# A change to a kernel

A Trainium2 kernel in raw Bass. Each change is traced through the code before it is run; then its result is given, and at the end why.

## The inputs

The reference program's inputs, by name, type and shape:

~~~text
x: float32 [32, 64, 256]
ctx_512: float32 [32, 64, 64]
L0_attn_conv_w: float32 [256, 1, 4]
L0_attn_conv_b: float32 [256]
L0_attn_x_proj_w: float32 [160, 256]
L0_attn_dt_proj_w: float32 [256, 128]
L0_attn_dt_proj_b: float32 [256]
L0_attn_A_log: float32 [256, 16]
L0_attn_D_param: float32 [256]
L0_xattn_Wq: float32 [2048, 256]
L0_xattn_w_kc_q: float32 [16, 128, 192]
L0_xattn_w_kc_kv: float32 [16, 128, 64]
L0_xattn_W_qr: float32 [16, 192, 64]
L0_xattn_W_kr: float32 [16, 64, 64]
L0_xattn_Wo: float32 [256, 2048]
L0_ffn_gate_w: float32 [8, 256]
L0_ffn_w1: float32 [8, 256, 176]
L0_ffn_w2: float32 [8, 176, 256]
L0_ffn_w3: float32 [8, 256, 176]
L0_ffn_sw1: float32 [256, 176]
L0_ffn_sw2: float32 [176, 256]
L0_ffn_sw3: float32 [256, 176]
~~~

## The kernel

This version passes the check below. Parts that the changes do not touch are left out, as marked.

~~~python
import numpy as np
import concourse.bass as bass
import concourse.mybir as mybir
from contextlib import ExitStack
P = 128
D = 256
KD = D // P
T_ALL, SEQ = 2048, 64
GT = 512
NG = T_ALL // GT
TT = GT // P
NB = GT // SEQ
# ... lines 13 to 15 left out
HP = H // 2
QT = 2 * DQ // P
E, HID = 8, 176
MT = -(-((E + 1) * HID) // P)
RING, RING2 = 2, 3
WIDE = KD * QT * P
SLOT3 = 3
# ... lines 23 to 30 left out
assert len(UNITS) == HP + 1 + MT and sum(UNITS) == NS
def pool_adds(g):
    return FIRST_ADDS if isinstance(g, int) and g == 0 else POOL_ADDS
def states(step, ahead):
    first = sum(UNITS[:step])
    return range(first, first + UNITS[step]) if ahead else range(0)
LN_PARTS = (1, 1, 2)
def ln_var(k):
    return 2 * TT // LN_PARTS[k] + 2
def ln_out(k):
    return 3 * TT // LN_PARTS[k] + 6
CONV_N = KD * TAPS
SPLITS = HP + MT
SP_M, SP_DT, SP_N = 1, 12, 13
SMALL = 1 / 64
SPLIT_N = 4
UNIT_N = 4
TAIL_YT, TAIL_X1, TAIL_N = 2, 4, 4
KV_N = 5
# ... lines 50 to 56 stand in the diff
POOL_ADDS = (1, 2)
DOWN_LAG = 7
GATE_N = 29
FFN_N = 2
def before(g, per, s, depth):
    return g * per + max(0, s + 1 - depth)
CREDIT = {"sync": {"out_done": 16},
          "tensor": dict.fromkeys(["pe_hu", "pe_ctx", "pe_sc", "pe_w2", "pe_qp", "pe_at", "pe_comb",
                                   "pe_qb"], 1),
          "scalar": dict.fromkeys(["act_g", "act_hq", "act_b", "act_c"], 1),
          "gpsimd": dict.fromkeys(["pool_at", "pool_act", "pool_hc", "kv"], 1),
          "vector": dict.fromkeys(["x2_ready", "ffn", "unit", "tail", "y_add"], 1)}
CREDIT_OF = {name: c for names in CREDIT.values() for name, c in names.items()}
class Sems(dict):
    def at(self, name, n):
        return self[name], n + CREDIT_OF.get(name, 0)
class Steps:
    def __init__(self, eng, s, name, per):
        self.eng, self.s, self.name, self.per, self.k, self.base = eng, s, name, per, 0, 0
    def start(self, round_):
        assert self.k in (0, self.per), (self.k, self.per)
# ... lines 78 to 82 left out
    def at(self, k):
        return self.s.at(self.name, self.base + k)
# ... lines 85 to 87 left out
def build(nc, a, out):
# ... lines 89 to 91 left out
    with ctx:
        def sb(name, shape, dt=f32):
            return ctx.enter_context(nc.sbuf_tensor(name, shape, dt))
        def sem(name):
            return ctx.enter_context(nc.semaphore(name))
        ident = sb("ident", [P, P])
        sel_bc = sb("sel_bc", [96, 2 * NS, P], bf16)
        sel_comb = sb("sel_comb", [96, MT, P], bf16)
        rope_q = sb("rope_q", [P, 2, QT, SEQ])
        rope_k = sb("rope_k", [P, 2, DC])
        conv_w = sb("conv_w", [P, KD, TAPS])
        vecs = sb("vecs", [P, 3, KD])
        conv_b, dt_b, d_par = vecs[:, 0, :], vecs[:, 1, :], vecs[:, 2, :]
        a_neg = sb("a_neg", [P, KD, NS])
        xp_dt = sb("xp_dt", [P, KD, RANK])
        xp_bc = sb("xp_bc", [P, KD, 96])
        dtw = sb("dtw", [RANK, D])
        gate_w = sb("gate_w", [P, KD, E])
        gate_hi, gate_lo = sb("gate_hi", [P, KD, E], f32r), sb("gate_lo", [P, KD, E], f32r)
        prio = sb("prio", [P, E])
        minus_half = sb("minus_half", [P, TT])
        n_mat = sb("n_mat", [P, HP, 2, 4, DC])
        u_mat = sb("u_mat", [P, HP, D])
# ... lines 115 to 120 stand in the diff
        x1 = sb("x1", [P, TT, D])
        x2 = sb("x2", [P, TT, D])
        ln_stats = [sb(f"ln_stats{k}", [P, TT, 6]) for k in range(3)]
        ln_mv = [sb(f"ln_mv{k}", [P, TT, 2]) for k in range(3)]
        ln_s = [sb(f"ln_s{k}", [P, 3, TT]) for k in range(3)]
        conv_in = sb("conv_in", [P, KD, NB, SEQ + TAPS - 1])
        xc = sb("xc", [P, KD, GT])
        dt_ = sb("dt", [P, KD, GT])
        u = sb("u", [P, KD, GT])
        da = sb("da", [P, 2, KD, GT])
        v = sb("v", [P, KD, GT])
        h = sb("h", [P, SLOTS, KD, GT])
        y = sb("y", [P, KD, GT])
        b_sb = sb("b_sb", [P, 2, GT])
        c_sb = sb("c_sb", [P, 2, GT])
        bc_parts = sb("bc_parts", [96, GT], bf16)
        xn1 = v[:, :, :].rearrange("p k t -> p (k t)").rearrange("p (t d) -> p t d", t=TT)
        acc = v
# ... lines 139 to 153 left out
        at = [0]
        def part(n, start=None):
            if start is not None:
# ... lines 157 to 159 left out
            assert at[0] <= REGION, at[0]
# ... lines 161 to 174 left out
        sm_s = sb("sm_s", [P, 3, NB])
        act_h = part(MT * GT, 0).rearrange("p (m n) -> p m n", m=MT)
        th_f = part(2 * GT).rearrange("p (k n) -> p k n", k=2)
        xn3 = region[:, 0:TT * D].rearrange("p (t d) -> p t d", t=TT)
        gw = part(2 * GT).rearrange("p (k n) -> p k n", k=2)
        gt = [sb(f"gt{k}", [P, TT, E]) for k in range(7)]
        g_s = sb("g_s", [P, 8, TT])
        g_bf = sb("g_bf", [P, 2, TT, E], bf16)
        comb = sb("comb", [P, TT, 96])
        comb_t = sb("comb_t", [96, GT], bf16)
        bank = [ctx.enter_context(nc.psum_tensor(f"bank{i}", [P, GT], f32)) for i in range(8)]
        dtc_ps, bc_ps = bank[0], bank[1]
        q_ps, r2, r3 = [bank[3], bank[4], bank[5]], bank[6], bank[7]
        x3_ps = [bank[5], bank[6]]
        w2_ps = [bank[2], bank[6]]
        x1_ps = tail_ps = [bank[0], bank[1]]
        z_ps = [bank[2], bank[0]]
        def hu_ps(use):
# ... lines 193 to 199 stand in the diff
            tail pe_yt pe_x2t act_hq
            kv pe_kv act_kb pe_qb prod_done pe_qp act_qp pe_sc softmax act_ex pool_at pe_at act_at pe_ctx
            act_ctx pe_wo x2_ready pe_x3t act_x3t pe_logit act_ge gate pe_comb act_comb pe_hu pe_g act_tf
            ffn act_g pool_act pe_w2 pe_prep1 pe_prep2 pe_prep3 prep2_out prep3_out""".split()
        s = Sems((n, sem(n)) for n in names)
        def split_of(n):
            slot = n % SLOT3
            if n < HP:
                return [w_hl[:, slot, i, :].rearrange("p (k c) -> p k c", k=KD) for i in range(2)]
            return [w_hl[:, slot, i, 0:2 * KD * P].rearrange("p (w k c) -> p w k c", w=2, k=KD) for i in range(2)]
        def fold_view(hd, i):
            view = split_of(hd // 2)[i]
            return view[:, :, (hd % 2) * DQ:(hd % 2 + 1) * DQ]
        def w_bytes(n):
            return WIDE if n < HP else 2 * KD * P
        def loads_of(g, n):
            slot = n % SLOT3
            return f"ld_w_{slot}", (g * len(range(slot, SPLITS, SLOT3)) + n // SLOT3 + 1) * 16
# ... lines 218 to 220 left out
        def _(sp):
            for name, c in CREDIT["sync"].items():
                sp.sem_inc(s[name], c)
            def load(name, dst, src):
                sp.dma_start(dst, src).then_inc(s[name], 16)
            def load_x(g):
                sp.wait_ge(*s.at("tail", g * TAIL_N))
                load("ld_x", x_raw[:, :, :], a["x"][bass.ds(g * GT, GT), :].rearrange("(n p) d -> p n d", p=P))
            def load_ctx(g):
                sp.wait_ge(*s.at("kv", g * KV_N))
                src = a["ctx"][bass.ds(g * GT, GT), :].rearrange("(b l) d -> l b d", l=SEQ)
                for dup in range(2):
                    load("ld_c", kr[dup * SEQ:(dup + 1) * SEQ, :, :], src)
            def load_w2(g, m):
                sp.wait_ge(*s.at("pe_w2", before(g, MT, m, RING2)))
                load(f"ld_w2_{m % RING2}", w2[:, m % RING2], a["w2"][m])
            def load_w13(m):
# ... lines 238 to 250 stand in the diff
                elif n >= SLOT3:
# ... lines 252 to 262 stand in the diff
                        load_w2(g, m - DOWN_LAG)
                for m in range(MT - DOWN_LAG, MT):
                    load_w2(g, m)
                    if ahead and m == MT - DOWN_LAG + RING2 - 1:
                        for n in range(SLOT3):
                            load_split(g + 1, n)
            load_x(0)
            load("ld_ident", ident[:, :], a["ident"])
            load("ld_mix", conv_w[:, :, :], a["conv_w"])
            load("ld_mix", vecs[:, :, :], a["vecs"])
            load("ld_mix", a_neg[:, :, :], a["a_log"])
            load("ld_mix", xp_dt[:, :, :], a["xp_dt"])
            load("ld_mix", xp_bc[:, :, :], a["xp_bc"])
            load("ld_mix", dtw[:, :], a["dtw"])
            load("ld_mix", sel_bc[:, :, :], a["sel_bc"])
            load("ld_const", rope_k[:, :, :], a["rope_k"])
            load("ld_const", rope_q[:, :, :, :], a["rope_q"])
            load("ld_const", sel_comb[:, :, :], a["sel_comb"])
            load("ld_const", gate_w[:, :, :], a["gate_w"])
            load("ld_const", prio[:, :], a["prio"])
            load_ctx(0)
            load("ld_prep1", wq_in, a["wq"])
            load("ld_prep1", wkq_in, a["wkq"])
# ... lines 286 to 292 stand in the diff
            load("ld_prep2", wkv_in, a["wkv"])
# ... lines 294 to 305 stand in the diff
            def store(g):
# ... lines 307 to 322 stand in the diff
            for name, c in CREDIT["gpsimd"].items():
                pool.sem_inc(s[name], c)
            for k, (t, val) in enumerate([
                    (conv_in[:, :, :, 0:TAPS - 1], 0.0),
                    (minus_half[:, :], -0.5),
                    (bd[0:SEQ, :, SEQ:], 0.0), (bd[SEQ:, :, 0:SEQ], 0.0),
                    (da[:, :, :, 0:GT:SEQ], 0.0),
                    (n_mat[:, :, :, 1:3, :], 0.0),
                    (comb[:, :, :], 0.0)]):
                nc.gpsimd.memset(t, val).then_inc(s["mem_set"], 1)
                pool.wait_ge(*s.at("mem_set", k + 1))
            nc.gpsimd.memset(comb[:, :, E:E + 1], 0.5).then_inc(s["mem_set"], 1)
            pool.wait_ge(*s.at("mem_set", 8))
            def rstd(k, g):
                dve_sem, pool_sem = LN_SEM[k]
                for part_ in range(LN_PARTS[k]):
                    ts = slice(part_ * TT // LN_PARTS[k], (part_ + 1) * TT // LN_PARTS[k])
# ... lines 340 to 388 left out
            rstd(1, 0)
            rstd(0, 1)
            def body(g, ahead, further):
                for p in range(HP):
                    norm(g, p)
                    for n in states(p, ahead):
                        unit(g + 1, n)
                rstd(2, g)
                for n in states(HP, ahead):
                    unit(g + 1, n)
                if ahead:
                    rope_keys(g + 1)
                for m in range(MT):
                    ffn_tile(g, m)
                    for n in states(HP + 1 + m, ahead):
                        unit(g + 1, n)
                if ahead:
# ... lines 406 to 415 stand in the diff
                act.sem_inc(s[name], c)
            def evict(dst, src, name):
                nc.scalar.activation(dst, src, ACT.Copy).then_inc(s[name], 1)
            act.wait_ge(*s.at("ld_mix", 7 * 16))
            nc.scalar.activation(a_neg[:, :, :], a_neg[:, :, :], ACT.Exp).then_inc(s["a_ready"], 1)
            def front_conv_in(g):
                act.wait_ge(*s.at("pe_x1t", g + 1))
                for k in range(KD):
                    evict(conv_in[:, k, :, TAPS - 1:], x1_ps[k][:, :].rearrange("p (b t) -> p b t", b=NB),
                          "act_conv_in")
            def front_tanh(g):
                act.wait_ge(*s.at("conv", (g + 1) * CONV_N))
                nc.scalar.activation(th_c, acc[:, :, :], ACT.Tanh).then_inc(s["act_tanh"], 1)
            def front_proj(g):
                act.wait_ge(*s.at("pe_proj", 2 * g + 1))
                evict(dt_raw, dtc_ps[:, :], "act_dt_raw")
                act.wait_ge(*s.at("pe_proj", 2 * g + 2))
                evict(bc_hi, bc_ps[0:96, :], "act_bc_hi")
                evict(bc_parts[0:32, :], bc_ps[0:32, :], "act_bc_part")
            def front_z(g):
                act.wait_ge(*s.at("pe_z", g + 1))
                for k in range(KD):
                    nc.scalar.activation(zs[:, k, :], z_ps[k][:, :], ACT.Identity,
                                         bias=dt_b[:, k:k + 1]).then_inc(s["act_z"], 1)
# ... lines 440 to 451 left out
            def take_b(g, n):
                act.wait_ge(*s.at("pe_b", g * NS + n + 1))
                act.wait_ge(*s.at("unit", before(g, NS, n, 2) * UNIT_N))
                evict(b_sb[:, n % 2, :], bc_ps[:, :], "act_b")
            def take_c(g, n):
                act.wait_ge(*s.at("pe_c", g * NS + n + 1))
                act.wait_ge(*s.at("pool_hc", before(g, NS, n, 2)))
                evict(c_sb[:, n % 2, :], dtc_ps[:, :], "act_c")
# ... lines 460 to 463 left out
            def tail_hq(g):
                act.wait_ge(*s.at("pe_x2t", g + 1))
                act.wait_ge(*s.at("pe_hu", g * MT))
                for k in range(KD):
                    evict(x_hi[:, k, :], tail_ps[k][:, :], "act_hq")
            def keys(g):
                act.wait_ge(*s.at("pe_kv", g + 1))
                act.wait_ge(*s.at("pe_sc", g * HP))
                for k, b in enumerate((q_ps[1], r3)):
                    evict(kb[:, 4 * k:4 * k + 4, :], b[:, :].rearrange("p (b c) -> p b c", c=P), "act_kb")
            def pair_qp(g, p):
# ... lines 475 to 477 left out
                evict(qp, r2[:, :], "act_qp")
            def pair_at(g, p):
# ... lines 480 to 482 left out
                evict(at_t, r3[:, :].rearrange("p (b s) -> p b s", b=NBP), "act_at")
# ... lines 484 to 491 left out
            def pair_ctx(g, p):
# ... lines 493 to 496 left out
                evict(ctx_t[:, p, :], r3[:, :], "act_ctx")
            def ffn_tile(g, m):
                n = g * MT + m
                act.wait_ge(*s.at("pe_hu", n + 1))
                act.wait_ge(*s.at("pool_act", before(g, MT, m, 2)))
                nc.scalar.activation(th_f[:, m % 2, :], hu_ps(2 * m)[:, :], ACT.Tanh,
                                     scale=0.5).then_inc(s["act_tf"], 1)
            def ffn_gate(g, m):
                n = g * MT + m
                act.wait_ge(*s.at("pe_g", n + 1))
                act.wait_ge(*s.at("pool_act", before(g, MT, m, 2)))
                evict(gw[:, m % 2, :], r3[:, :], "act_g")
            act.wait_ge(*s.at("ld_ident", 16))
            nc.scalar.mul(minus_id[:, :], ident[:, :], -1.0).then_inc(s["minus_ready"], 1)
            act.wait_ge(*s.at("a_ready", 1))
            nc.scalar.mul(a_neg[:, :, :], a_neg[:, :, :], -1.0).then_inc(s["a_ready"], 1)
            act.wait_ge(*s.at("a_ready", 2))
            front_conv_in(0)
            front_tanh(0)
# ... lines 516 to 540 stand in the diff
                    src = bank[3 + 2 * c + p % 2][:, 0:4 * DC].rearrange("p (b d) -> p b d", b=4)
                    evict(n_mat[:, p, c, 0:4:3, :], src[:, 0:4:3, :], "prep2_out")
                    for b, rows in ((1, slice(0, SEQ)), (2, slice(SEQ, P))):
                        evict(n_mat[rows, p, c, b, :], src[rows, b, :], "prep2_out")
                act.wait_ge(*s.at("pe_prep3", p + 1))
                evict(u_mat[:, p, :], bank[7][:, 0:D], "prep3_out")
            act.wait_ge(*s.at("ld_const", 80))
            evict(gate_hi[:, :, :], gate_w[:, :, :], "gate_split")
# ... lines 549 to 569 stand in the diff
                if ahead:
                    front_conv_in(g + 1)
                for p in range(HP):
                    now = states(p, ahead)
                    pair_qp(g, p)
                    if ahead and p == 0:
                        front_tanh(g + 1)
                    if ahead and p == 1:
                        front_z(g + 1)
                    for n in now[:1]:
                        take_b(g + 1, n)
                    if p:
                        pair_at(g, p - 1)
                    for n in now[:1]:
                        take_c(g + 1, n)
# ... lines 585 to 590 stand in the diff
                        take_b(g + 1, n)
                    if p:
                        pair_ctx(g, p - 1)
                    for n in now[1:]:
                        take_c(g + 1, n)
                        decay(g + 1, n)
                    if ahead and p == 0:
                        front_proj(g + 1)
                pair_at(g, HP - 1)
                pair_ctx(g, HP - 1)
                for n in states(HP, ahead):
                    fetch(g + 1, n)
                for j in range(2):
                    act.wait_ge(*s.at("pe_x3t", 2 * g + j + 1))
                    evict(x_hi[:, :, j * GT // 2:(j + 1) * GT // 2],
                          x3_ps[j][:, :].rearrange("p (k n) -> p k n", k=KD), "act_x3t")
                act.wait_ge(*s.at("pe_logit", g + 1))
                nc.scalar.activation(gt[0][:, :, :], r3[:, 0:TT * E].rearrange("p (t e) -> p t e", e=E),
                                     ACT.Exp, scale=-1.0).then_inc(s["act_ge"], 1)
                for m in range(MT):
                    now = states(HP + 1 + m, ahead)
                    if m == 1:
                        act.wait_ge(*s.at("pe_comb", g + 1))
                        evict(comb_t[:, :], r3[0:96, :], "act_comb")
                        ffn_gate(g, 0)
                    for n in now:
                        take_b(g + 1, n)
                    ffn_tile(g, m)
                    if m >= 2:
                        ffn_gate(g, m - 1)
                    for n in now:
                        take_c(g + 1, n)
                        decay(g + 1, n)
                ffn_gate(g, MT - 1)
# ... lines 625 to 633 stand in the diff
                dve.sem_inc(s[name], c)
            V = nc.vector
            ln = [Steps(dve, s, LN_SEM[k][0], ln_out(k)) for k in range(3)]
            def layernorm(k, g, x, xn, part_=0, meanwhile=None):
                st, mv, w = ln_stats[k], ln_mv[k], ln_s[k]
                n = g * LN_PARTS[k] + part_
                tiles = range(part_ * TT // LN_PARTS[k], (part_ + 1) * TT // LN_PARTS[k])
                ts = slice(tiles[0], tiles[-1] + 1)
                step = ln[k].start(n)
                for t in tiles:
                    step.mark(V.bn_stats(st[:, t, :], x[:, t, :]))
                dve.wait_ge(*step.at(len(tiles)))
                step.mark(V.memset(w[:, 2, ts], 0.0))
                for t in tiles:
                    step.mark(V.bn_aggr(mv[:, t, :], st[:, t, :]))
                dve.wait_ge(*step.at(2 * len(tiles) + 1))
                step.mark(V.tensor_scalar(w[:, 0, ts], mv[:, ts, 1], EPS, None, ALU.add))
                if meanwhile:
# ... lines 652 to 692 left out
            def front_abs(g):
                soft.start(g)
                dve.wait_ge(*s.at("act_z", (g + 1) * KD))
# ... lines 696 to 864 left out
            def body(g, ahead, further):
                products(g, 0)
                if ahead:
                    front_conv(g + 1)
                for p in range(HP):
                    softmax_max(g, p)
                    if ahead and p == 0:
                        front_silu(g + 1)
                    if p + 1 < HP:
                        products(g, p + 1)
                    softmax_inv(g, p)
                    for step in FRONT[p] if ahead else ():
                        front[step](g + 1)
                    for n in states(p, ahead):
                        unit(g + 1, n)
                dve.wait_ge(*s.at("out_done", g * 16))
                for j in range(2):
                    dve.wait_ge(*s.at("pe_wo", 2 * g + j + 1))
                    V.tensor_tensor(x2[:, 2 * j:2 * j + 2, :], x1[:, 2 * j:2 * j + 2, :],
                                    q_ps[j][:, :].rearrange("p (t d) -> p t d", t=2),
                                    ALU.add).then_inc(s["x2_ready"], 1)
                    dve.wait_ge(*s.at("x2_ready", g * 4 + j + 1))
                    layernorm(2, g, x2, xn3, j, (lambda: x3_lo(g, 0)) if j else None)
                for n in states(HP, ahead):
                    unit(g + 1, n)
                x3_lo(g, 1)
                route(g)
                route_parts(g)
                ffn_tile(g, 0)
                for m in range(MT):
                    if m:
                        ffn_tile(g, m)
                    for n in states(HP + 1 + m, ahead):
                        unit(g + 1, n)
                if ahead:
                    tail(g + 1)
                    if further:
                        front_ln(g + 2, lambda: hq_lo(g + 1))
                    else:
                        hq_lo(g + 1)
                dve.wait_ge(*s.at("pe_w2", (g + 1) * MT))
# ... lines 906 to 915 stand in the diff
                pe.sem_inc(s[name], c)
            mm = nc.tensor.matmul
            def group(b, pairs, name=None):
                for i_, (l, r) in enumerate(pairs):
                    last = mm(b, l, r, start=i_ == 0, stop=i_ == len(pairs) - 1)
                if name:
                    last.then_inc(s[name], 1)
            def passes(hi, lo, k, cols=slice(0, GT)):
                return [(hi, x_hi[:, k, cols]), (hi, x_lo[:, k, cols]), (lo, x_hi[:, k, cols])]
            def to_channels(xn, banks, name, tiles=range(TT)):
                for k in range(KD):
                    for t in tiles:
                        last = nc.tensor.transpose(banks[k][:, t * P:(t + 1) * P], xn[:, t, k * P:(k + 1) * P],
                                                   ident[:, :])
                last.then_inc(s[name], 1)
            def front_x1t(g, wait_lo):
                pe.wait_ge(*s.at("ln1", (g + 1) * ln_out(0)))
# ... lines 933 to 951 left out
            def send_c(g, n):
                if n == 0:
                    pe.wait_ge(*s.at("act_z", (g + 1) * KD))
# ... lines 955 to 975 left out
            def query(g, p):
# ... lines 977 to 980 left out
                lo, hi = split_of(p)
# ... lines 982 to 989 left out
            def latent_query(g, p):
# ... lines 991 to 997 left out
                for i_, (t, c) in enumerate(todo):
                    for hd in range(2):
                        blk, tile = (t, t) if hd == 0 else (2 + t, 1 + t)
                        last = mm(r2[hd * DC:(hd + 1) * DC, :], n_mat[:, p, c, blk, :], prod[:, tile, c, :],
                                  start=i_ == 0, stop=i_ == len(todo) - 1)
                last.then_inc(s["pe_qp"], 1)
            def scores(g, p):
# ... lines 1005 to 1008 left out
                for bp in range(NBP):
                    for o in range(2):
                        b = 2 * bp + o
                        last = mm(r2[o * SEQ:(o + 1) * SEQ, bp * P:(bp + 1) * P], qp[:, b * SEQ:(b + 1) * SEQ],
# ... lines 1013 to 1023 left out
            def context(g, p):
                n = g * HP + p
                pe.wait_ge(*s.at("act_at", n + 1))
                for b in range(NB):
                    last = mm(r3[:, b * SEQ:(b + 1) * SEQ], bd[:, b, :],
# ... lines 1029 to 1031 left out
            def project(g, p, j):
# ... lines 1033 to 1035 left out
                for t in (2 * j, 2 * j + 1):
                    last = mm(q_ps[j][:, (t % 2) * D:(t % 2 + 1) * D], ctx_t[:, p, t * P:(t + 1) * P],
# ... lines 1038 to 1041 left out
            def half_up(g, m, w, j):
                use = 2 * m + w
                pe.wait_ge(*s.at(*loads_of(g, HP + m)))
                lo, hi = split_of(HP + m)
# ... lines 1046 to 1050 left out
                for i_, (l, x) in enumerate(pairs):
                    last = mm(hu_ps(use)[:, cols], l, x, start=(j, i_) == (0, 0),
# ... lines 1053 to 1055 left out
            def ffn_up(g, m, w, ahead):
                use = 2 * m + w
                pe.wait_ge(*s.at(*loads_of(g, HP + m)))
                lo, hi = split_of(HP + m)
                if use < 5:
                    pe.wait_ge(*s.at("x3_lo", 2 * g + 2))
                    if ahead:
                        pe.wait_ge(*s.at("act_z", (g + 2) * KD))
# ... lines 1064 to 1076 left out
            def logits(g, j):
                pe.wait_ge(*s.at("x3_lo", 2 * g + j + 1))
                pe.wait_ge(*s.at("act_ctx", (g + 1) * HP))
                for t in (2 * j, 2 * j + 1):
                    pairs = [pair for k in range(KD)
                             for pair in passes(gate_hi[:, k, :], gate_lo[:, k, :], k, slice(t * P, (t + 1) * P))]
                    for i_, (w, x) in enumerate(pairs):
                        last = mm(r3[:, t * E:(t + 1) * E], x, w, start=(t, i_) == (0, 0),
# ... lines 1085 to 1094 left out
            def ffn_down(g, m, ahead):
                n = g * MT + m
                pe.wait_ge(*s.at("pool_act", n + 1))
                slot = m % RING2
                pe.wait_ge(*s.at(f"ld_w2_{slot}", (g * len(range(slot, MT, RING2)) + m // RING2 + 1) * 16))
                if m == 0:
                    pe.wait_ge(*s.at("ffn", (g * MT + 2) * FFN_N + 1))
                for t in range(TT):
                    last = mm(w2_ps[t // 2][:, (t % 2) * D:(t % 2 + 1) * D], act_h[:, m, t * P:(t + 1) * P],
                              w2[:, slot, :], start=m == 0 and t % 2 == 0, stop=m == MT - 1, skip_group_check=True)
                last.then_inc(s["pe_w2"], 1)
            pe.wait_ge(*s.at("ld_ident", 16))
            front_x1t(0, False)
            pe.wait_ge(*s.at("ld_const", 80))
            pe.wait_ge(*s.at("ld_mix", 7 * 16))
            front_proj(0)
            front_z(0)
            def fold_query(hd):
                if hd >= 2:
                    pe.wait_ge(*s.at("fold_lo", hd - 1))
                for k in range(KD):
                    last = mm(bank[3 + hd % 2][:, k * DQ:(k + 1) * DQ], wq_in[:, hd, k * P:(k + 1) * P],
                              wkq_in[:, hd, :], start=k == 0, stop=False, skip_group_check=True)
                last.then_inc(s["pe_prep1"], 1)
            def fold_rest(hd):
                pe.wait_ge(*s.at("fold_hi", hd + 1))
                mm(bank[3 + hd % 2][:, 0:KD * DQ].rearrange("p (k c) -> p k c", k=KD), minus_id[:, :],
                   fold_view(hd, 1), start=False, stop=True, skip_group_check=True).then_inc(s["pe_fold"], 1)
            def w13_whole(m):
                pe.wait_ge(*s.at(f"ld_w13_{m % RING}", (m // RING + 1) * 16))
                if m:
                    pe.wait_ge(*s.at("w13_lo", m))
                mm(bank[2][:, :], ident[:, :], w13[:, m % RING].rearrange("p w k c -> p (w k c)"), start=True,
# ... lines 1128 to 1134 stand in the diff
                if p >= 2:
                    pe.wait_ge(*s.at("prep2_out", (p - 1) * 6))
                for c in range(2):
                    rows = slice(c * R, (c + 1) * R)
                    wqr = wqr_in[rows, 2 * p:2 * p + 2, :].rearrange("p h q -> p (h q)")
                    for blk, (tile, hd) in enumerate(((0, 0), (1, 0), (1, 1), (2, 1))):
                        last = mm(bank[3 + 2 * c + p % 2][:, blk * DC:(blk + 1) * DC],
                                  wqr[:, tile * P:(tile + 1) * P], wkr_in[rows, 2 * p + hd, :],
                                  start=blk == 0, stop=blk == 3, skip_group_check=True)
                last.then_inc(s["pe_prep2"], 1)
                if p >= 1:
                    pe.wait_ge(*s.at("prep3_out", p))
                for hd in range(2):
                    last = mm(bank[7][hd * DC:(hd + 1) * DC, 0:D], wkv_in[:, 2 * p + hd, :],
                              wo_in[:, 2 * p + hd, :], start=True, stop=True)
                last.then_inc(s["pe_prep3"], 1)
            send_b(0, 0)
            send_c(0, 0)
# ... lines 1153 to 1169 stand in the diff
                    fold_pair(n - NS // 2)
                if n + 1 < NS:
                    send_b(0, n + 1)
                    send_c(0, n + 1)
            tail_yt(0)
            tail_x2t(0)
            pe.wait_ge(*s.at("gate_split", 2))
            pe.wait_ge(*s.at("prep2_out", HP * 6))
            pe.wait_ge(*s.at("prep3_out", HP))
            keys(0)
            def body(g, ahead):
                query(g, 0)
                if ahead:
                    front_x1t(g + 1, True)
                for p in range(HP):
                    now = states(p, ahead)
                    latent_query(g, p)
                    if ahead and p == 1:
# ... lines 1188 to 1193 stand in the diff
                    for n in now[:1]:
                        send_c(g + 1, n)
                    if p + 1 < HP:
                        query(g, p + 1)
                    for n in now[1:]:
                        send_b(g + 1, n)
                    if p:
                        context(g, p - 1)
                    for n in now[1:]:
                        send_c(g + 1, n)
                    if ahead and p == 0:
                        front_proj(g + 1)
                for p in range(HP - 1):
                    project(g, p, 0)
                weights_t(g, HP - 1)
                project(g, 0, 1)
                context(g, HP - 1)
                project(g, 1, 1)
                project(g, HP - 1, 0)
                for n in states(HP, ahead):
                    send_b(g + 1, n)
                    send_c(g + 1, n)
                for p in range(2, HP):
                    if p == HP - X3_EARLY:
                        x3_rows(g, 0)
                    project(g, p, 1)
                logits(g, 0)
                first = ((0, 0), (0, 1), (1, 0))
                for m, w in first:
# ... lines 1223 to 1236 left out
                        last.then_inc(s["pe_comb"], 1)
                        ffn_gate(g, 0)
                    for n in now:
                        send_b(g + 1, n)
                    if m >= 2:
                        ffn_up(g, m, 1, ahead)
                    if m >= 2:
                        ffn_gate(g, m - 1)
                    for n in now:
                        send_c(g + 1, n)
                    if m >= DOWN_LAG:
                        ffn_down(g, m - DOWN_LAG, ahead)
                ffn_gate(g, MT - 1)
                for m in range(MT - DOWN_LAG, MT):
                    if ahead and m == MT - DOWN_LAG + TAIL_AT[0]:
                        tail_yt(g + 1)
                    if ahead and m == MT - DOWN_LAG + TAIL_AT[1]:
                        tail_x2t(g + 1)
# ... lines 1255 to 1263 stand in the diff
    return np.repeat(np.sin(f), 2, axis=-1), np.repeat(np.cos(f), 2, axis=-1)
def constants():
    sin_q, cos_q = rope_table(SEQ, DQ)
    sin_k, cos_k = rope_table(SEQ, DC)
    j = np.arange(QT * P) % DQ
    half = DQ // 2
    sin_t = (sin_q[:, (j + half) % DQ] * np.where(j < half, 1.0, -1.0)).T
    rope_q = np.stack([cos_q[:, j].T, sin_t]).reshape(2, QT, P, SEQ).transpose(2, 0, 1, 3)
    sign = np.where(np.arange(DC) < DC // 2, -1.0, 1.0)
    rope_k = np.tile(np.stack([cos_k, sin_k * sign], axis=1), (2, 1, 1))
    sel_bc = np.zeros((96, 2 * NS, P))
    sel_comb = np.zeros((96, MT * P))
    for part in range(3):
        for r in range(2 * NS):
            sel_bc[32 * part + r, r, :] = 1
        for e in range(E + 1):
            sel_comb[32 * part + e, e * HID:(e + 1) * HID] = 1
    f32 = np.float32
# ... lines 1282 to 1285 left out
def laid_out(x, ctx_512, L0_attn_conv_w, L0_attn_conv_b, L0_attn_x_proj_w, L0_attn_dt_proj_w, L0_attn_dt_proj_b,
# ... lines 1287 to 1301 left out
    return {
# ... lines 1303 to 1313 left out
        "w13": np.stack([packed(L0_ffn_w1, L0_ffn_sw1), packed(L0_ffn_w3, L0_ffn_sw3)], axis=2),
# ... lines 1315 to 1326 left out
~~~

## The check

Each version is built for the chip and then run in the instruction-level simulator with its race detector on. The run must end, and the outputs must be finite and agree with the reference within bounds. A version can fail by a data race, a semaphore race, a deadlock, NaN or inf, wrong values, a read of memory that it has not written, or a refusal by the build. The simulator fills memory that was never written with NaN and refuses most reads of bytes that still belong to an earlier tile.

## Change 1, to the kernel above

~~~diff
--- before.py
+++ after.py
@@ -50,7 +50,8 @@
 PROD_N = 2 * QT
 SM_MAX, SM_N = 1, 2
 FOLDS = 4
-SPLIT_AT = 3
+SPLIT_AT = (2, 3, 3, 4, 4, 4, 5, 5, 5, 6, 6, 7, 7)
+assert len(SPLIT_AT) == MT
 SLOTS = 3
 ADD_LAG = 2
 FIRST_ADDS = (1, 3, 5, 7, 9, 11, 13)
@@ -115,6 +116,7 @@
         w2 = sb("w2", [P, RING2, D])
         w13 = sb("w13", [P, RING, 2, KD, P])
         w_hl = sb("w_hl", [P, SLOT3, 2, WIDE], f32r)
+        w13_hl = sb("w13_hl", [P, RING, 2, 2 * KD * P], f32r)
         minus_id = sb("minus_id", [P, P], f32r)
         split_dram = nc.dram_tensor("w_split", (SPLITS, P, 2, WIDE), f32, kind="Internal").ap()
         x_raw = sb("x_raw", [P, TT, D])
@@ -193,7 +195,7 @@
             return bank[(3, 4, 5, 6, 2)[use]] if use < 5 else bank[3 + (use - 5) % 3]
         names = """ld_ident ld_const ld_mix ld_prep1 ld_prep2 ld_x ld_c ld_w13_0 ld_w13_1 ld_w2_0 ld_w2_1 ld_w2_2 out_done
             gate_split hq_lo x3_lo minus_ready
-            fold_hi pe_fold fold_lo w13_hi pe_w13 w13_lo st_w_0 st_w_1 st_w_2 ld_w_0 ld_w_1 ld_w_2
+            fold_hi pe_fold fold_lo w13_hi pe_w13 w13_lo st_w_0 st_w_1 st_w_2 st_w13_0 st_w13_1 ld_w_0 ld_w_1 ld_w_2
             mem_set a_ready conv_scaled ln1 ln2 ln3 pow1 pow2 pow3
             pe_x1t act_conv_in conv act_tanh xc_ready pe_proj act_dt_raw act_bc_hi act_bc_part bc_split
             pe_z act_z softplus act_e act_ln pe_b pe_c act_c act_b act_da unit pool_hc y_add
@@ -238,13 +240,16 @@
                 if m >= RING:
                     sp.wait_ge(*s.at("pe_w13", m - RING + 1))
                 load(f"ld_w13_{m % RING}", w13[:, m % RING], a["w13"][m])
-            def keep_split(n):
-                if n < HP:
-                    sp.wait_ge(*s.at("fold_lo", 2 * n + 2))
-                else:
-                    sp.wait_ge(*s.at("w13_lo", n - HP + 1))
-                sp.dma_start(split_dram[n, :, :, 0:w_bytes(n)],
-                             w_hl[:, n % SLOT3, :, 0:w_bytes(n)].bitcast(f32)).then_inc(s[f"st_w_{n % SLOT3}"], 16)
+            def keep_query(n):
+                sp.wait_ge(*s.at("fold_lo", 2 * n + 2))
+                sp.dma_start(split_dram[n, :, :, :],
+                             w_hl[:, n % SLOT3, :, :].bitcast(f32)).then_inc(s[f"st_w_{n % SLOT3}"], 16)
+            def keep_w13(m):
+                sp.wait_ge(*s.at("w13_lo", m + 1))
+                sp.dma_start(split_dram[HP + m, :, :, 0:2 * KD * P],
+                             w13_hl[:, m % RING, :, :].bitcast(f32)).then_inc(s[f"st_w13_{m % RING}"], 16)
+                if m + RING < MT:
+                    load_w13(m + RING)
             def load_split(g, n, fresh=False):
                 if n >= SLOT3 + HP:
                     sp.wait_ge(*s.at("pe_hu", g * MT + n - SLOT3 - HP + 1))
@@ -252,11 +257,17 @@
                     sp.wait_ge(*s.at("pe_qb", (g * HP + n - SLOT3 + 1) * QT))
                 elif not fresh:
                     sp.wait_ge(*s.at("pe_hu", g * MT - SLOT3 + n + 1))
+                if g == 0 and n >= HP:
+                    sp.wait_ge(*s.at(f"st_w13_{(n - HP) % RING}", 16 * ((n - HP) // RING + 1)))
                 load(f"ld_w_{n % SLOT3}", w_hl[:, n % SLOT3, :, 0:w_bytes(n)].bitcast(f32),
                      split_dram[n, :, :, 0:w_bytes(n)])
             def stream(g, ahead):
-                for n in range(SLOT3, HP):
-                    load_split(g, n)
+                for p in range(HP):
+                    if p + SLOT3 < HP:
+                        load_split(g, p + SLOT3)
+                    for m in range(MT):
+                        if g == 0 and SPLIT_AT[m] == p:
+                            keep_w13(m)
                 for m in range(MT):
                     load_split(g, HP + m)
                     if m >= DOWN_LAG:
@@ -286,7 +297,7 @@
             for m in range(RING):
                 load_w13(m)
             for n in range(HP):
-                keep_split(n)
+                keep_query(n)
             sp.wait_ge(*s.at("pe_prep1", H))
             sp.wait_ge(*s.at("kv", KV_N))
             load("ld_prep2", wo_in, a["wo"])
@@ -294,12 +305,8 @@
             load("ld_prep2", wkr_in[0:R], a["wkr"])
             load("ld_prep2", wkr_in[R:2 * R], a["wkr"])
             load("ld_prep2", wqr_in, a["wqr"])
-            for m in range(MT):
-                keep_split(HP + m)
-                if m + RING < MT:
-                    load_w13(m + RING)
-            for slot in range(SLOT3):
-                sp.wait_ge(*s.at(f"st_w_{slot}", 16 * (SPLITS // SLOT3)))
+            for n in range(HP - SLOT3, HP):
+                sp.wait_ge(*s.at(f"st_w_{n % SLOT3}", 16 * (n // SLOT3 + 1)))
             for n in range(SLOT3):
                 load_split(0, n, fresh=True)
             load_x(1)
@@ -307,16 +314,13 @@
                 sp.wait_ge(*s.at("x2_ready", (g + 1) * 4))
                 sp.dma_start(out[bass.ds(g * GT, GT), :].rearrange("(n p) d -> p n d", p=P),
                              x2[:, :, :]).then_inc(s["out_done"], 16)
-            with sp.Fori(0, NG - 2) as i:
-                load_ctx(i + 1)
-                stream(i, True)
-                load_x(i + 2)
-                store(i)
-            load_ctx(NG - 1)
-            stream(NG - 2, True)
-            store(NG - 2)
-            stream(NG - 1, False)
-            store(NG - 1)
+            for g in range(NG):
+                if g + 1 < NG:
+                    load_ctx(g + 1)
+                stream(g, g + 1 < NG)
+                if g + 2 < NG:
+                    load_x(g + 2)
+                store(g)
             sp.wait_ge(*s.at("out_done", 16 * NG))
         @block.gpsimd
         def _(pool):
@@ -406,10 +410,8 @@
                     rstd(1, g + 1)
                     if further:
                         rstd(0, g + 2)
-            with pool.Fori(0, NG - 2) as i:
-                body(i, True, True)
-            body(NG - 2, True, False)
-            body(NG - 1, False, False)
+            for g in range(NG):
+                body(g, g + 1 < NG, g + 2 < NG)
         @block.scalar
         def _(act):
             for name, c in CREDIT["scalar"].items():
@@ -516,25 +518,24 @@
             front_proj(0)
             front_z(0)
             front_log(0)
-            def slot_free(n):
-                if n >= SLOT3:
-                    act.wait_ge(*s.at(f"st_w_{n % SLOT3}", 16 * (n // SLOT3)))
             def folded(hd):
                 return bank[3 + hd % 2][:, 0:KD * DQ].rearrange("p (k c) -> p k c", k=KD)
             def fold_hi(hd):
                 act.wait_ge(*s.at("pe_prep1", hd + 1))
-                slot_free(hd // 2)
+                if hd // 2 >= SLOT3:
+                    act.wait_ge(*s.at(f"st_w_{hd // 2 % SLOT3}", 16 * (hd // 2 // SLOT3)))
                 evict(fold_view(hd, 1), folded(hd), "fold_hi")
             def fold_lo(hd):
                 act.wait_ge(*s.at("pe_fold", hd + 1))
                 evict(fold_view(hd, 0), folded(hd), "fold_lo")
             def w13_hi(m):
                 act.wait_ge(*s.at(f"ld_w13_{m % RING}", (m // RING + 1) * 16))
-                slot_free(HP + m)
-                evict(split_of(HP + m)[1], w13[:, m % RING], "w13_hi")
+                if m >= RING:
+                    act.wait_ge(*s.at(f"st_w13_{m % RING}", 16 * (m // RING)))
+                evict(w13_hl[:, m % RING, 1, :], w13[:, m % RING].rearrange("p w k c -> p (w k c)"), "w13_hi")
             def w13_lo(m):
                 act.wait_ge(*s.at("pe_w13", m + 1))
-                evict(split_of(HP + m)[0], bank[2][:, :].rearrange("p (w k c) -> p w k c", w=2, k=KD), "w13_lo")
+                evict(w13_hl[:, m % RING, 0, :], bank[2][:, :], "w13_lo")
             def fold_pair(p):
                 act.wait_ge(*s.at("pe_prep2", p + 1))
                 for c in range(2):
@@ -549,21 +550,16 @@
             act.wait_ge(*s.at("mem_set", 8))
             fetch(0, 0)
             for n in range(NS):
-                m = n - SPLIT_AT
                 for hd in range(FOLDS * n, min(FOLDS * n + FOLDS, H)):
                     fold_hi(hd)
                     if hd:
                         fold_lo(hd - 1)
                     if hd == H - 1:
                         fold_lo(hd)
-                if 0 <= m < MT:
-                    w13_hi(m)
                 if n >= NS // 2:
                     fold_pair(n - NS // 2)
                 if n + 1 < NS:
                     fetch(0, n + 1)
-                if 0 <= m < MT:
-                    w13_lo(m)
             tail_hq(0)
             keys(0)
             def body(g, ahead):
@@ -585,6 +581,10 @@
                     pair_exp(g, p)
                     if ahead and p == LOG_AT:
                         front_log(g + 1)
+                    for m in range(MT):
+                        if g == 0 and SPLIT_AT[m] == p:
+                            w13_hi(m)
+                            w13_lo(m)
                     for n in now[:1]:
                         decay(g + 1, n)
                     for n in now[1:]:
@@ -625,9 +625,8 @@
                 if ahead:
                     tail_hq(g + 1)
                     keys(g + 1)
-            with act.Fori(0, NG - 1) as i:
-                body(i, True)
-            body(NG - 1, False)
+            for g in range(NG):
+                body(g, g + 1 < NG)
         @block.vector
         def _(dve):
             for name, c in CREDIT["vector"].items():
@@ -906,10 +905,8 @@
                 for j, b in enumerate(w2_ps):
                     V.tensor_tensor(x2[:, 2 * j:2 * j + 2, :], x2[:, 2 * j:2 * j + 2, :],
                                     b[:, :].rearrange("p (t d) -> p t d", t=2), ALU.add).then_inc(s["x2_ready"], 1)
-            with dve.Fori(0, NG - 2) as i:
-                body(i, True, True)
-            body(NG - 2, True, False)
-            body(NG - 1, False, False)
+            for g in range(NG):
+                body(g, g + 1 < NG, g + 2 < NG)
         @block.tensor
         def _(pe):
             for name, c in CREDIT["tensor"].items():
@@ -1128,7 +1125,7 @@
                    stop=False)
             def w13_rest(m):
                 pe.wait_ge(*s.at("w13_hi", m + 1))
-                mm(bank[2][:, :], minus_id[:, :], w_hl[:, (HP + m) % SLOT3, 1, 0:2 * KD * P], start=False,
+                mm(bank[2][:, :], minus_id[:, :], w13_hl[:, m % RING, 1, :], start=False,
                    stop=True).then_inc(s["pe_w13"], 1)
             def fold_pair(p):
                 pe.wait_ge(*s.at("fold_lo", H))
@@ -1153,17 +1150,12 @@
             pe.wait_ge(*s.at("ld_prep1", 32))
             pe.wait_ge(*s.at("minus_ready", 1))
             for n in range(NS):
-                m = n - SPLIT_AT
-                if 0 <= m < MT:
-                    w13_whole(m)
                 for hd in range(FOLDS * n, min(FOLDS * n + FOLDS, H)):
                     fold_query(hd)
                     if hd:
                         fold_rest(hd - 1)
                     if hd == H - 1:
                         fold_rest(hd)
-                if 0 <= m < MT:
-                    w13_rest(m)
                 if n == NS // 2:
                     pe.wait_ge(*s.at("ld_prep2", 5 * 16))
                 if n >= NS // 2:
@@ -1188,6 +1180,10 @@
                         front_z(g + 1)
                     for n in now[:1]:
                         send_b(g + 1, n)
+                    for m in range(MT):
+                        if g == 0 and SPLIT_AT[m] == p:
+                            w13_whole(m)
+                            w13_rest(m)
                     if p:
                         weights_t(g, p - 1)
                     scores(g, p)
@@ -1255,9 +1251,8 @@
                     ffn_down(g, m, ahead)
                 if ahead:
                     keys(g + 1)
-            with pe.Fori(0, NG - 1) as i:
-                body(i, True)
-            body(NG - 1, False)
+            for g in range(NG):
+                body(g, g + 1 < NG)
 def rope_table(length, dim):
     inv = (1.0 / 10000.0 ** (np.arange(0, dim, 2, dtype=np.float32) / dim)).astype(np.float32)
     f = np.arange(length, dtype=np.float32)[:, None] * inv[None, :]
~~~

### Trace

1. The hunks in order.
   - `SPLIT_AT` becomes a 13-tuple with an assert on MT.
   - `w13_hl` is added in SBUF: RING 2 slots, f32r.
   - Semaphores `st_w13_0/1` are added.
   - `keep_split` becomes `keep_query` (w_hl, `st_w_*`) and `keep_w13` (w13_hl, `st_w13_*`, next `load_w13`).
   - `load_split` gains a wait on `st_w13_*` for g == 0, n >= HP.
   - `stream` interleaves split loads with `keep_w13`.
   - The preamble keeps only the query splits and waits on the last SLOT3 of them.
   - The sync, gpsimd, scalar, vector and tensor `Fori` loops become Python loops.
   - ACT: `slot_free` is inlined for folds; `w13_hi` and `w13_lo` write `w13_hl`. Their calls leave the NS loop and enter `body`, after `pair_exp(g, p)`.
   - PE: `w13_rest` reads `w13_hl`. `w13_whole` and `w13_rest` leave the NS loop and enter `body`, after `send_b`, before `weights_t` and `scores`. Both use bank[2].

2. Sizes. (E+1)*HID = 1584, so MT = ceil(1584/128) = 13, and the tuple has 13 entries: the assert holds. The line defining H is left out. The old final wait used SPLITS // SLOT3 for every slot, which fits SPLITS = 21 and HP = 8; the new tuple reaches p = 7, which also fits. Each tile m from 0 to 12 is then visited once: m=0 at p=2; 1,2 at p=3; 3,4,5 at p=4; 6,7,8 at p=5; 9,10 at p=6; 11,12 at p=7.

3. Space and operands. `w13_hl` takes 2*2*512*4 = 8192 bytes per partition. The `region` and `part` sizes are left out, so no total can be formed. `evict(w13_hl[:, m % RING, 1, :], w13...rearrange("p w k c -> p (w k c)"))` moves 512 elements to 512. bank[2] is 512 fp32, one bank. `w13_rest` has a 128x128 f32r stationary and a 512-column f32r moving operand. All these shapes match, and ACT may read PSUM and write SBUF.

4. Does the preamble wait name reachable counts? For n = 5, 6, 7 the slots are 2, 0, 1 and the counts 16*(1+1)=32, 16*3=48, 16*3=48. Slot 0 holds n=0,3,6: 48. Slot 1 holds 1,4,7: 48. Slot 2 holds 2,5: 32. Every count equals the total issued, so the wait is exact and all query rows are in DRAM before `load_split(0, n, fresh=True)`.

5. DRAM rows HP+m. `keep_w13(m)` stores to `split_dram[HP + m]` and increments `st_w13_{m % 2}`. `load_split(0, 8)` waits for st_w13_0 >= 16, m=2 needs 32, m=12 needs 112. Could a later store on the same semaphore fill an earlier count? Store m+2 needs w13_lo(m+2), which follows `act.wait_ge(... st_w13 ..., 16 * (m // RING))` in `w13_hi(m+2)`, so store m is whole first. That wait also protects the slot of `w13_hl` from being overwritten while its store reads it.

6. Reuse of the raw `w13` slot. `load_w13(m + RING)` waits for pe_w13 >= m+1. That increment is on `w13_rest(m)`, which followed w13_hi(m) by the wait `w13_hi, m + 1`, and w13_whole(m) on the same queue. Both readers are finished.

7. Now the positions in the two bodies, g=0. At p=2 PE runs:
   - `latent_query(0, 2)`
   - `send_b` if a state is due
   - `w13_whole(0)`, waiting ld_w13_0 >= 16, which the preamble load meets
   - `w13_rest(0)`, beginning `pe.wait_ge(*s.at("w13_hi", m + 1))`, so w13_hi >= 1
   - `weights_t(0, 1)`
   - `scores(0, 2)`

   `w13_hi` is in no CREDIT list, so the number really is 1, and it starts at 0.

8. Who raises w13_hi to 1? Only `evict(w13_hl[:, m % RING, 1, :], ..., "w13_hi")` in ACT's `w13_hi(0)`. The preamble calls are removed, so the first call is in ACT's body at p=2. ACT at p=2 runs:
   - `pair_qp(0, 2)`
   - `take_b` if due
   - `pair_at(0, 1)`
   - `take_c` if due
   - `pair_exp(0, 2)`
   - perhaps `front_log`
   - `w13_hi(0)`, `w13_lo(0)`

   Can ACT reach `w13_hi(0)` while PE stands in `w13_rest(0)`? `pair_at(0, 1)` evicts r3 into `at_t`: the transposed weights of pair 1. PE produces them in `weights_t(0, 1)`, which stands behind `w13_rest(0)`. The wait lines in `pair_at` are left out, but data that PE has yet to issue cannot be there. `pair_exp(0, 2)` likewise needs the scores of pair 2, from `scores(0, 2)`, also behind `w13_rest(0)`.

9. Is there a way round? The Trainium skill's PSUM page has ScalarE's queue strict FIFO, and its TensorE page lets only LDWEIGHTS be pulled ahead while matmuls stay in program order. A semaphore wait in PE's stream stops what follows it. DVE's `softmax_max(0, 2)` needs scores too and raises nothing named w13_hi. The cycle is therefore closed: PE waits for w13_hi(0) on ACT; ACT waits for weights_t(0, 1) on PE. No timing avoids it. In the old code both calls were in the NS loop, away from attention, with `w13_hi(m)` issued after folds that PE had put ahead of `w13_rest(m)`.

10. SP in the meantime: at p=2 it issues `load_split(0, 5)`, then `keep_w13(0)` waits for w13_lo >= 1, never raised. SP stalls as a consequence and later loads never go out.

11. bank[2] before the stall. `z_ps = [bank[2], bank[0]]`; PE writes z at p=1 and ACT reads it in `front_z(1)`. `w13_whole(0)` at p=2 has no bank wait for m=0. Is ACT's read past? One printed act_z wait on PE is in `send_c(·, 0)`, and UNITS is left out. `latent_query(0, 2)` rewrites r2, whose scores of pair 1 are consumed by ACT's `pair_exp(0, 1)` issued after `front_z(1)`. That would order it through ACT's FIFO, but the waits at 991 to 997 are left out. A race here is possible, not shown.

12. Later bank[2] use (hu use 4) comes after `logits`, which waits for act_ctx at HP, issued after w13_lo(12) on ACT. The unrolled loops keep the old flags: g=0..NG-3 further, NG-2 ahead only, NG-1 neither. With NG=4 they match.

13. Weighing. The PE/ACT cycle at g=0, p=2, m=0 holds on every schedule. The bank[2] race is only possible, and the space total cannot be formed. The forecast is a hang with PE standing in `w13_rest(0)` and ACT standing no further than `pair_at(0, 1)` or `pair_exp(0, 2)`.

Verdict before the run: it deadlocks (chance of passing: 3 in 100).

### Result

The version deadlocked.

~~~text
DeadlockException: Deadlock detected!
simulate(): machine quiescent with 8 timeline(s) still parked — deadlock:
  Core 0: ACT waits for PE, PE waits for ACT.
  Core 0: ACT is stuck at I-1437 (EventSemaphore, just before kernel.py:420): pe_at (Sem178) is 2 and must be >= 3. PE I-5780 (Matmult, kernel.py:1019) would add 1, but comes 5 instructions after I-5774, where PE is stuck; 30 more instructions would add to it.
  Core 0: PE is stuck at I-5774 (Matmult, kernel.py:1128): w13_hi (Sem120) is 0 and must be >= 1. ACT I-1454 (Activation, kernel.py:420) would add 1, but comes 14 instructions after I-1437, where ACT is stuck; 12 more instructions would add to it.
  Core 0: DVE is stuck at I-3337 (TensorReduce, kernel.py:789): pe_sc (Sem174) is 3 and must be >= 4. PE I-5789 (Matmult, kernel.py:1009) would add 1, but comes 13 instructions after I-5774, where PE is stuck; 29 more instructions would add to it.
  Core 0: SP is stuck at I-116 (DMACopy, kernel.py:249): w13_lo (Sem122) is 0 and must be >= 1. ACT I-1456 (Activation, kernel.py:420) would add 1, but comes 15 instructions after I-1437, where ACT is stuck; 12 more instructions would add to it.
  Core 0: PL is stuck at I-572 (EventSemaphore, just before kernel.py:381): softmax (Sem175) is 4 and must be >= 6. DVE I-3337 (TensorReduce, kernel.py:789) would add 1, but DVE is stuck at it; 59 more instructions would add to it.
~~~

## Trying a fix

Steps 8 and 9 found it. PE, at line 1128, needs w13_hi 1 against 0. ACT must first see pe_at 3, now 2, from weights_t(0, 1), five instructions behind PE's stop. The step's `w13_rest` calls have to follow weights_t, scores and send_c(now[:1]).

~~~diff
--- before.py
+++ after.py
@@ -1181,8 +1181,4 @@
                     for n in now[:1]:
                         send_b(g + 1, n)
-                    for m in range(MT):
-                        if g == 0 and SPLIT_AT[m] == p:
-                            w13_whole(m)
-                            w13_rest(m)
                     if p:
                         weights_t(g, p - 1)
@@ -1192,4 +1188,8 @@
                     if p + 1 < HP:
                         query(g, p + 1)
+                    for m in range(MT):
+                        if g == 0 and SPLIT_AT[m] == p:
+                            w13_whole(m)
+                            w13_rest(m)
                     for n in now[1:]:
                         send_b(g + 1, n)
~~~

ACT's calls before w13_hi(m) need weights_t(p - 1), scores(p) and send_c(now[:1]), all now ahead of w13_rest on PE; query(p + 1) also frees DVE. The block stays before send_b(now[1:]). Likely, the act_qp wait in scores(0, 2) also orders bank[2] after front_z(1). Left-out waits in query or front_log could hide another cycle, and the unrolled rounds are untested; neither outweighs the direct cure. Chance of passing: 80 in 100.

The patched version passed the check.

The run confirms that moving the block breaks the cycle and that the detector finds no race on bank[2]; it was not run on a chip. The patch cures the fault and gives up `w13_whole` ahead of `weights_t`. "have to follow" holds only with ACT's order kept: `w13_hi` and `w13_lo` before `pair_at` should break this cycle too (not run). The bank[2] order was guessed from left-out lines; an explicit act_z wait in `w13_whole(0)` would show it.

## Why change 1 failed

The deciding rule is in the code: each engine obeys its waits in its own order, so a wait may not stand ahead of work that the other engine needs before it can answer. In the first kernel the calls stood in the NS loop, away from attention. The Trainium skill's PSUM page gives ScalarE strict FIFO and matmuls program order, so a chip would hang too (not run).

The trace in hindsight. Steps 7 to 9 decided it. Steps 8 and 9 rested partly on left-out wait lines in `pair_at` and `pair_exp`; the message now shows the `pair_at` wait. Step 10's SP stall is confirmed. Step 11's doubt about bank[2] was tested even in the deadlocked run: PE is stuck in `w13_rest(0)`, so it had issued `w13_whole(0)`, with ACT past `front_z(1)`, and the detector reported nothing. In the patched version `w13_whole(0)` comes after `scores(0, 2)`, and the detector reports nothing there; the act_at wait in `context(0, 0)` already orders it, as ACT issues `pair_at(0, 0)` after `front_z(1)`. That run says nothing of the earlier position. Step 3's open space total is settled, since the build reached execution.

To carry over. When a handshake between two in-order engines is moved into a loop that already has its own handshakes, write both engines' order for one trip. Check that no wait stands ahead of work the other engine needs before it can issue the answering increment.
